# A change to a kernel

A Trainium2 kernel in Tile. Each change is traced through the code before it is run; then its result is given, and at the end why.

## The inputs

From the reference program:

~~~python
kernel_name = 'mk_xattn_ffn_d4_seqx_r8_c1eb67'
~~~

The reference program's inputs, by name, type and shape:

~~~text
x: float32 [4, 256, 256]
ctx_2048: float32 [4, 1601, 256]
pos_BxS2: int32 [4, 1601]
itok_BxS_4096_4607: int32 [4, 256]
L0_xattn_W_qkv: float32 [768, 256]
L0_xattn_W_o: float32 [256, 256]
L0_xattn_beta_q: float32 []
L0_xattn_beta_k: float32 []
L0_xattn_gate: float32 []
L0_xattn_log_tau: float32 []
L0_ffn_W1: float32 [8, 256, 512]
L0_ffn_b1: float32 [8, 512]
L0_ffn_W2: float32 [8, 512, 512]
L0_ffn_b2: float32 [8, 512]
L0_ffn_W3: float32 [8, 512, 256]
L0_ffn_b3: float32 [8, 256]
L0_ffn_Wg: float32 [256, 8]
L0_ffn_bg: float32 [8]
L1_xattn_Wq: float32 [2048, 256]
L1_xattn_Wk: float32 [512, 256]
L1_xattn_Wv: float32 [512, 256]
L1_xattn_Wo: float32 [256, 2048]
L1_xattn_q_norm_w: float32 [128]
L1_xattn_k_norm_w: float32 [128]
L1_ffn_weight: float32 [256, 256]
L1_ffn_scale_weight: float32 [256]
L1_ffn_bias: float32 [256]
L2_xattn_q_w: float32 [256, 256]
L2_xattn_q_b: float32 [256]
L2_xattn_k_w: float32 [256, 256]
L2_xattn_k_b: float32 [256]
L2_xattn_v_w: float32 [256, 256]
L2_xattn_v_b: float32 [256]
L2_xattn_k_img_w: float32 [256, 256]
L2_xattn_k_img_b: float32 [256]
L2_xattn_v_img_w: float32 [256, 256]
L2_xattn_v_img_b: float32 [256]
L2_xattn_o_w: float32 [256, 256]
L2_xattn_o_b: float32 [256]
L2_xattn_norm_q_w: float32 [256]
L2_xattn_norm_k_w: float32 [256]
L2_xattn_norm_k_img_w: float32 [256]
L2_ffn_Wg: float32 [256, 8]
L2_ffn_W1: float32 [8, 256, 352]
L2_ffn_W3: float32 [8, 256, 352]
L2_ffn_W2: float32 [8, 352, 256]
L2_ffn_sw1: float32 [256, 352]
L2_ffn_sw3: float32 [256, 352]
L2_ffn_sw2: float32 [352, 256]
L3_xattn_Wq: float32 [256, 2048]
L3_xattn_Wk: float32 [256, 512]
L3_xattn_Wv: float32 [256, 512]
L3_xattn_Wo: float32 [2048, 256]
L3_xattn_q_norm_w: float32 [128]
L3_xattn_k_norm_w: float32 [128]
L3_ffn_w_gate: float32 [256, 8]
L3_ffn_w_gate_up: float32 [8, 256, 256]
L3_ffn_w_down: float32 [8, 128, 256]
L3_ffn_w_sh_gate_up: float32 [256, 1024]
L3_ffn_w_sh_down: float32 [512, 256]
~~~

## The kernel

This version passes the check below. Parts that the changes do not touch are left out, as marked.

~~~python
import math
from contextlib import ExitStack, contextmanager
import concourse.bass as bass
import concourse.tile as tile
from concourse import mybir
from concourse._compat import with_exitstack
from concourse.masks import make_identity, make_upper_triangular
F32 = mybir.dt.float32
I32 = mybir.dt.int32
AF = mybir.ActivationFunctionType
ALU = mybir.AluOpType
AX = mybir.AxisListType
P = 128
B = 4
S = 256
D = 256
NC_ = 2
NJ = B * S // P
NCTX = 1601
IMG = 257
TXT = NCTX - IMG
E = 8
TOPK0 = 54
KVH, GRP, HD = 4, 4, 128
# ... lines 25 to 32 left out
LOWEST = -3.4e38
MAGIC = 12582912.0
PI = math.pi
PI_IN = 3.1415925
PI2_A = 6.28125
PI2_B = 0.0019340515136718750
PI2_C = 2.0 * PI - PI2_A - PI2_B
# ... lines 40 to 42 left out
def kernel_body(ctx: ExitStack, tc: tile.TileContext, A, out: bass.AP):
    nc = tc.nc
    pp = ctx.enter_context(tc.tile_pool(name="persist", bufs=1))
    sm = ctx.enter_context(tc.tile_pool(name="small", bufs=4))
    pools = {}
    def ps_tile(shape, tag):
        return pools["ps"].tile(shape, F32, tag=tag, name=tag, bufs=pools[tag])
    def ps_sc():
        return ps_tile([P, 2, 512], "sc")
    def ps_tr():
        return ps_tile([P, 512], "tr")
    def ps_acc():
        return ps_tile([P, 512], "acc")
# ... lines 56 to 65 stand in the diff
                    )
            yield
    def wslot():
        return pools["w"].tile([P, 4096], F32, tag="w", name="w")
    turn = [0]
    def evac(o, i, engines="av"):
        e = engines[turn[0] % len(engines)]
        turn[0] += 1
        if e == "v":
            nc.vector.tensor_copy(o, i)
        else:
            nc.scalar.copy(o, i)
    X = [pp.tile([P, D], F32, tag=f"x{j}", name=f"x{j}") for j in range(NJ)]
# ... lines 79 to 82 left out
    ident = pp.tile([P, P], F32, tag="ident", name="ident")
    make_identity(nc, ident)
    mhalf = pp.tile([P, E], F32, tag="mhalf", name="mhalf")
    nc.gpsimd.memset(mhalf, -0.5)
    revi = pp.tile([P, E], F32, tag="revi", name="revi")
    nc.gpsimd.iota(revi, [[-1, E]], base=E, channel_multiplier=0, allow_small_or_imprecise_dtypes=True)
    cst = pp.tile([P, 72], F32, tag="cst", name="cst")
    nc.sync.dma_start(cst, A["consts"])
    hmask, invf = cst[:, 0:8], cst[:, 8:72]
    def rsqrt(dst, src, mul, eps, n, k):
        t = small([P, E], "rsq_t")
        nc.vector.tensor_scalar(t[:n, :k], src, mul, eps, ALU.mult, ALU.add)
        nc.gpsimd.tensor_tensor(dst, t[:n, :k], mhalf[:n, :k], ALU.pow)
# ... lines 96 to 102 stand in the diff
                for tt in range(2):
                    j = hf * 4 + pr * 2 + tt
                    st = small([P, 6], "bnst")
                    nc.vector.bn_stats(st, X[j])
                    mv = small([P, 2], "bnmv")
                    nc.vector.bn_aggr(mv, st)
                    rstd = small([P, 1], "rstd")
                    rsqrt(rstd, mv[:, 1:2], 1.0, 1e-5, P, 1)
                    xl = nat[j] if nat is not None else small([P, D], "xl", 2)
                    nc.vector.tensor_scalar(xl, X[j], mv[:, 0:1], rstd, ALU.subtract, ALU.mult)
                    for c in range(NC_):
                        nc.tensor.transpose(pv[:, c, tt * P : (tt + 1) * P], xl[:, c * P : (c + 1) * P], ident)
# ... lines 115 to 123 left out
    def residual(j, ps):
        nc.vector.tensor_tensor(X[j], ps, X[j], ALU.add)
    def bc(ap, n):
        return ap.unsqueeze(2).to_broadcast([P, NJ, n])
    def router(pool, xT, wg, bias=None):
        ps = ps_acc()
        pv = ps[:, 0 : NJ * E].rearrange("p (j e) -> p j e", e=E)
# ... lines 131 to 133 left out
        lg = pool.tile([P, NJ, E], F32, tag="lg", name="lg")
# ... lines 135 to 138 left out
        mx = small([P, NJ], "rt_mx")
# ... lines 140 to 145 left out
        pr = pool.tile([P, NJ, E], F32, tag="probs", name="probs")
        nc.vector.tensor_tensor(pr, lg, bc(s, E), ALU.mult)
        return pr
    def first_max(pool, p, tag):
        mx = small([P, NJ], tag + "_m")
        nc.vector.tensor_reduce(mx, p, AX.X, ALU.max)
        oh = pool.tile([P, NJ, E], F32, tag=tag, name=tag)
# ... lines 153 to 155 left out
        nc.vector.tensor_reduce(w, oh, AX.X, ALU.max)
        nc.vector.tensor_tensor(oh, oh, bc(w, E), ALU.is_equal)
        return mx, oh
    def top2(pool, p):
        m1, o1 = first_max(pool, p, "oh1")
        rest = pool.tile([P, NJ, E], F32, tag="rest", name="rest")
        nc.vector.scalar_tensor_tensor(
            rest.rearrange("p j e -> p (j e)"), o1.rearrange("p j e -> p (j e)"), -2.0,
            p.rearrange("p j e -> p (j e)"), ALU.mult, ALU.add,
        )
        m2, o2 = first_max(pool, rest, "oh2")
# ... lines 167 to 173 stand in the diff
        rounds = -(-TOPK0 // 8)
        PIECES = [(0, 512), (512, 512), (1024, 512), (1536, NCTX - 1536)]
        with (
            tc.tile_pool(name="l0a", bufs=2) as pool,
            tc.tile_pool(name="l0a1", bufs=1) as one,
            tc.manual_schedule(engines={ET.PE, ET.Activation, ET.DVE, ET.Pool}),
        ):
            w = one.tile([P, 1024], F32, tag="w", name="w")
            nc.sync.dma_start(w, A["l0a_w"])
            wq = w[:, 0:512].rearrange("p (c o) -> p c o", c=NC_)
            wo = w[:, 512:1024].rearrange("p (c o) -> p c o", c=NC_)
# ... lines 185 to 187 left out
            def fetch(b):
                t = pool.tile([P, NC_, NCTX], F32, tag="ctxT", name="ctxT")
                for o, n in PIECES if b == 0 else [(0, NCTX)]:
                    nc.sync.dma_start(t[:, :, o : o + n], A["ctxT"][b][:, :, o : o + n])
                cn = pool.tile([P, len(ch), D], F32, tag="cn", name="cn")
                nc.sync.dma_start(
                    cn[:, 0:full, :], A["ctx"][b, 0 : full * P, :].rearrange("(c p) d -> p c d", p=P)
                )
                nc.sync.dma_start(cn[0 : NCTX - full * P, full, :], A["ctx"][b, full * P :, :])
                state[b] = dict(ctxT=t, cn=cn)
            fetch(0)
# ... lines 199 to 204 stand in the diff
            def coefficient():
                nc.scalar.activation(al, sc4[:, 0:1], AF.Exp, scale=-1.0)
                nc.scalar.activation(tau, sc4[:, 1:2], AF.Exp)
                nc.vector.tensor_scalar_add(al, al, 1.0)
                nc.vector.reciprocal(al, al)
                nc.vector.tensor_scalar(coef, al, -1.0, 1.0, ALU.mult, ALU.add)
                nc.vector.tensor_tensor(coef, coef, sc4[:, 3:4], ALU.mult)
                nc.vector.tensor_tensor(al, al, sc4[:, 2:3], ALU.mult)
                nc.vector.tensor_tensor(coef, coef, al, ALU.add)
                nc.vector.tensor_scalar(coef, coef, D**-0.5, tau, ALU.mult, ALU.mult)
            def normed(b):
                xls = []
                def stats():
                    for j in (2 * b, 2 * b + 1):
                        st = small([P, 6], "bnst")
                        nc.vector.bn_stats(st, X[j])
                        mv = small([P, 2], "bnmv")
                        nc.vector.bn_aggr(mv, st)
                        rstd = small([P, 1], "rstd")
                        rsqrt(rstd, mv[:, 1:2], 1.0, 1e-5, P, 1)
                        xls.append((mv, rstd))
                def scale():
                    for i, j in enumerate((2 * b, 2 * b + 1)):
                        mv, rstd = xls[i]
                        xl = small([P, D], "xl", 2)
                        nc.vector.tensor_scalar(xl, X[j], mv[:, 0:1], rstd, ALU.subtract, ALU.mult)
                        xls[i] = xl
                def queries():
                    ps = ps_tr()
                    pv = ps.rearrange("p (c t) -> p c t", c=NC_)
# ... lines 235 to 237 left out
                    xT = pool.tile([P, NC_, S], F32, tag="xT", name="xT", bufs=1)
                    nc.scalar.copy(xT, pv)
                    ps = ps_acc()
                    pv = ps.rearrange("p (c t) -> p c t", c=NC_)
# ... lines 242 to 253 left out
                sc = pool.tile([P, NCTX], F32, tag="sc", name="sc", bufs=3)
# ... lines 255 to 294 left out
            def finish(i):
                nc.vector.scalar_tensor_tensor(
                    X[i], state.pop(("out", i))[:, :D], state["s", i], X[i], ALU.mult, ALU.add
                )
            stats, scale, queries = normed(0)
# ... lines 300 to 303 left out
            scores(0)
            for i in range(NJ):
                b, tt = divmod(i, 2)
                if tt == 0 and b and b + 1 < B:
                    fetch(b + 1)
                if tt == 0 and b + 1 < B:
                    stats, scale, queries = normed(b + 1)
                    stats()
                sc = state["sc", i]
                m8 = small([P, rounds, 8], "m8", 2)
                work = pool.tile([P, NCTX], F32, tag="work", name="work", bufs=1)
# ... lines 315 to 326 stand in the diff
                        if i:
                            use(i - 1)
                        if tt == 0 and b + 1 < B:
                            scale()
                            queries()
                        if i + 1 < NJ:
                            scores(i + 1)
                last = TOPK0 - 1
                thr = m8[:, last // 8, last % 8 : last % 8 + 1]
                s = small([P, 1], "s0")
# ... lines 337 to 435 stand in the diff
        nch = len(ch)
        lead = S // P if rope else 0
        W = nch * 32
        lens = [sum(max(0, min(32, n - 32 * r)) for _, n in ch) for r in range(4)]
        pairs = [ch[i : i + 2] for i in range(0, nch, 2)]
        units = B * KVH
        steps = [(u, tt, pr) for u in range(units) for tt in range(2) for pr in range(2)]
        ET = mybir.EngineType
        with (
            tc.tile_pool(name=key, bufs=2) as pool,
            tc.tile_pool(name=key + "1", bufs=1) as one,
            tc.manual_schedule(engines={ET.PE, ET.Activation, ET.DVE, ET.Pool}),
        ):
            if not rope:
                nw = one.tile([P, 2, HD], F32, tag="nw", name="nw")
# ... lines 451 to 461 left out
            todo = {}
            def at(slot, phase, *fs):
                todo.setdefault((slot, phase), []).extend(fs)
            def weights(u):
                kv = u % KVH
                w = pool.tile([P, 1536], F32, tag="w", name="w")
                wo = pool.tile([P, GRP, D], F32, tag="wo", name="wo", bufs=3)
                wq = w[:, 0:1024].rearrange("p (c o) -> p c o", c=NC_)
                wkv = w[:, 1024:1536].rearrange("p (c o) -> p c o", c=NC_)
                for t, n in ((wkv, "_wkv"), (wq, "_wq")):
                    nc.sync.dma_start(t, A[key + n].rearrange("p (c h o) -> p c h o", c=NC_, h=KVH)[:, :, kv, :])
                nc.sync.dma_start(wo, A[key + "_wo"].rearrange("p (k h o) -> p k h o", k=KVH, h=GRP)[:, kv])
                state[u] = dict(wq=wq, wkv=wkv, wo=wo)
# ... lines 475 to 482 left out
                def fetch():
                    if c0 >= lead:
                        v["x"] = pool.tile([P, NC_, 2 * P], F32, tag="cx", name="cx", bufs=4)
                        nc.sync.dma_start(v["x"][:, :, 0 : m * n], A["ctxT"][b, :, :, o : o + m * n])
                    if rope:
                        v["tab"] = pool.tile([P, 2, 2, HD], F32, tag="tab", name="tab", bufs=4)
                        nc.sync.dma_start(v["tab"][:, 0:m], tabs[b][:, c0 : c0 + m])
# ... lines 490 to 517 left out
                def transpose():
                    v["tr"] = ps_tr()
                    for i in range(m):
                        nc.tensor.transpose(v["tr"][:, i * P : i * P + n], v["k"][:n, i, :], ident[:n, :n])
# ... lines 522 to 552 left out
                def fetch():
                    if rope:
                        v["tab"] = pool.tile([P, 2, HD], F32, tag="tabq", name="tabq")
                        nc.sync.dma_start(v["tab"], tabs[b][:, nch + tt])
# ... lines 557 to 586 left out
                def transpose():
                    v["tr"] = ps_tr()
                    for g in range(GRP):
                        nc.tensor.transpose(v["tr"][:, g * P : (g + 1) * P], v["q"][:, g, :], ident)
# ... lines 591 to 594 left out
            def scores(i, q):
                u, tt, pr = steps[i]
                st = state[u]
# ... lines 598 to 600 left out
                if q % 2 == 0:
                    pes.append(pool.tile([P, 4, W], F32, tag="pe", name="pe", bufs=4))
                pe = pes[q // 2]
                made = []
                for a in range(2):
                    sc = scs[turn_sc[0] % 3]
# ... lines 607 to 615 left out
                def rest():
                    for sc, w, top, s in made:
                        nc.vector.tensor_reduce(top, sc, AX.X, ALU.max, negate=True)
                        nc.scalar.activation(w, sc, AF.Exp, bias=top, accum_out=s)
                return rest
            def combine(i):
                pes, ms = state.pop(steps[i])
                v = {}
                t = 4 * i
                def turn():
                    tr = ps_tr()
                    for k in range(2):
                        nc.tensor.transpose(tr[0:8, k * P : (k + 1) * P], ms[:, k, :], ident)
                    v["m"], v["s"] = (tr[0:8, k * P : (k + 1) * P].rearrange("p (r t) -> p r t", r=4) for k in range(2))
                def top():
                    v["top"] = small([P, 32], "top", 2)[0:8]
                    nc.vector.tensor_reduce(v["top"], v["m"].rearrange("p r t -> p t r"), AX.X, ALU.min)
                    v["f"] = small([P, 4, 32], "f", 2)[0:8]
                    nc.vector.tensor_tensor(v["f"], v["top"].unsqueeze(1).to_broadcast([8, 4, 32]), v["m"], ALU.subtract)
                    nc.scalar.activation(v["f"], v["f"], AF.Exp)
                def total():
                    fs = small([P, 4, 32], "fs", 2)[0:8]
                    nc.vector.tensor_tensor(fs, v["f"], v["s"], ALU.mult)
                    nc.vector.tensor_reduce(v["top"], fs.rearrange("p r t -> p t r"), AX.X, ALU.add)
                    nc.vector.reciprocal(v["top"], v["top"])
                    nc.vector.tensor_tensor(v["f"], v["f"], v["top"].unsqueeze(1).to_broadcast([8, 4, 32]), ALU.mult)
                    v["tr"] = ps_tr()
                    nc.tensor.transpose(v["tr"][:, 0:8], v["f"].rearrange("p r t -> p (r t)"), ident[0:8, 0:8])
                def scale(g):
                    if g == 0:
                        v["fac"] = small([P, 8], "fac", 2)
                        nc.vector.tensor_copy(v["fac"], v["tr"][:, 0:8])
                    for a in range(4):
                        w = pes[g][:, a, :]
                        nc.gpsimd.tensor_scalar(w, w, v["fac"][:, g * 4 + a : g * 4 + a + 1], 1.0, ALU.mult, ALU.mult)
                def blocks(g):
                    if g == 0:
# ... lines 653 to 664 left out
            def values(i):
# ... lines 666 to 669 left out
                def part(q):
                    if q == 0:
                        v["ps"] = ps_acc()
                    V, PT = state[u]["V"], state[steps[i]]
# ... lines 674 to 723 left out
    def linear(xT):
        with tc.tile_pool(name="l1f", bufs=1) as one:
# ... lines 726 to 730 left out
            ws = one.tile([P, NC_, D], F32, tag="ws", name="ws")
# ... lines 732 to 738 left out
    def image_text(xT):
        ch = chunks(NCTX)
        nch = len(ch)
# ... lines 742 to 749 left out
        ET = mybir.EngineType
        with (
            tc.tile_pool(name="l2a", bufs=2) as pool,
            tc.tile_pool(name="l2a1", bufs=1) as one,
            tc.manual_schedule(engines={ET.PE, ET.Activation, ET.DVE, ET.Pool}),
        ):
# ... lines 756 to 801 left out
            def fetch(b):
                state[b] = dict(
                    ctxT=load_ctxT(b),
                    KT=pool.tile([P, G4, NCTX], F32, tag="KT", name="KT"),
                    QT=pool.tile([P, G4, S], F32, tag="QT0", name="QT0"),
                )
# ... lines 808 to 817 left out
                    v["kb"] = pool.tile([P, D], F32, tag="kb", name="kb")
                    nc.vector.tensor_tensor(v["kb"], v["ps"][:, :D], qp[:, 0, :], ALU.add)
# ... lines 820 to 825 left out
                def transpose():
                    v["tr"] = ps_tr().rearrange("p (g t) -> p g t", g=G4)
                    for g in range(G4):
                        nc.tensor.transpose(
                            v["tr"][:, g, :], Q[:, tt, g * 4 : g * 4 + 4, :].rearrange("p h d -> p (h d)"), ident
                        )
# ... lines 832 to 866 left out
                def transpose():
                    v["tr"] = ps_tr().rearrange("p (g t) -> p g t", g=G4)
                    for g in range(G4):
                        nc.tensor.transpose(
                            v["tr"][:, g, :n], v["kp"][:n, g * 4 : g * 4 + 4, :].rearrange("p h d -> p (h d)"),
                            ident[:n, :n],
                        )
# ... lines 874 to 876 left out
            def maxima(i, m):
                b, g = groups[i]
                KT, QT, Q = state[b]["KT"], state[b]["QT"], qpads[b % 2]
# ... lines 880 to 902 left out
                def transpose():
                    v["tr"] = ps_tr()
                    for tt in range(2):
                        nc.tensor.transpose(
                            v["tr"][:, tt * P : (tt + 1) * P],
                            qpads[b % 2][:, tt, g * 4 : g * 4 + 4, :].rearrange("p h d -> p (h d)"), ident,
                        )
# ... lines 910 to 914 left out
            def weights(i, k):
                b, g = groups[i]
                KT, QT = state[b]["KT"], state["QT", i]
# ... lines 918 to 949 left out
                def copy():
                    v["oS"] = pool.tile([P, 512], F32, tag="oS", name="oS", bufs=1)
                    nc.scalar.copy(v["oS"], state["acc"].rearrange("p k t -> p (k t)"))
                def transpose():
                    v["tr"] = ps_tr()
                    for q in range(4):
                        nc.tensor.transpose(v["tr"][:, q * P : (q + 1) * P], v["oS"][:, q * P : (q + 1) * P], ident)
# ... lines 957 to 977 left out
                def turn():
                    v["tr"] = ps_tr()
                    for tt in range(2):
                        for c in range(NC_):
                            k = tt * NC_ + c
                            nc.tensor.transpose(
                                v["tr"][:, k * P : (k + 1) * P], state["ob"][:, tt, c * P : (c + 1) * P], ident
                            )
# ... lines 986 to 1040 left out
        n, wd = dst.shape[0], math.prod(dst.shape[1:])
# ... lines 1042 to 1046 left out
    def capacity_moe(xT, nat):
        with (
            tc.tile_pool(name="l2f", bufs=2) as pool,
            tc.tile_pool(name="l2f1", bufs=1) as one,
        ):
            wg = one.tile([P, NC_, E], F32, tag="wg", name="wg")
# ... lines 1053 to 1061 left out
            tri = one.tile([P, P], F32, tag="tri", name="tri")
            make_upper_triangular(nc, tri, val=1.0, diag=True)
            ones = one.tile([P, P], F32, tag="ones", name="ones")
# ... lines 1065 to 1074 left out
            place = one.tile([P, NJ, E], F32, tag="place", name="place")
# ... lines 1076 to 1145 left out
    def shared_moe(xT):
        with (
            tc.tile_pool(name="l3f", bufs=2) as pool,
            tc.tile_pool(name="l3f1", bufs=1) as one,
        ):
            wg = one.tile([P, NC_, E], F32, tag="wg", name="wg")
# ... lines 1152 to 1160 left out
            m1, m2, comb = top2(one, probs)
# ... lines 1162 to 1174 left out
            for gus, downs, e in parts:
                for hf in range(2):
# ... lines 1177 to 1183 left out
                    for t in range(4):
                        j = hf * 4 + t
                        ps = ps_tr()
                        for i, wd in enumerate(downs):
                            nc.tensor.matmul(
                                ps[:, :D], acts[:, i, t * P : (t + 1) * P], wd, start=(i == 0), stop=(i == len(downs) - 1)
                            )
                        if e is None:
                            residual(j, ps[:, :D])
                            nc.sync.dma_start(out[j * P : (j + 1) * P, :], X[j])
                        else:
                            nc.vector.scalar_tensor_tensor(
                                X[j], ps[:, :D], comb[:, j, e : e + 1], X[j], ALU.mult, ALU.add
                            )
# ... lines 1198 to 1206 stand in the diff
        linear(layernorm())
    with rings(0, sc=3, tr=1, acc=1):
        image_text(layernorm())
    with rings(3):
        with tc.tile_pool(name="nat", bufs=1) as natp:
            nat = [natp.tile([P, D], F32, tag=f"nat{j}", name=f"nat{j}") for j in range(NJ)]
            capacity_moe(layernorm(nat), nat)
    with rings(0, sc0=1, sc1=1, sc2=1, tr=4, acc=1):
        gqa(layernorm(), "l3a")
    with rings(3):
        shared_moe(layernorm())
# ... lines 1218 to 1259 left out
    both = lambda p: cat([g(p[0]).T, g(p[1]).T], 1)
# ... lines 1261 to 1292 left out
~~~

## The check

Each version is built for the chip and then run in the instruction-level simulator with its race detector on. The run must end, and the outputs must be finite and agree with the reference within bounds. A version can fail by a data race, a semaphore race, a deadlock, NaN or inf, wrong values, a read of memory that it has not written, or a refusal by the build. The simulator fills memory that was never written with NaN and refuses most reads of bytes that still belong to an earlier tile. Tile gives a tile its slot at its first write; tiles of one tag take their slots in the order in which the code first writes them, while other ready work may be reordered; a deadlock over slots is found when the kernel is built.

## Change 1, to the kernel above

~~~diff
--- before.py
+++ after.py
@@ -56,10 +56,10 @@
     def small(shape, tag, bufs=4):
         return sm.tile(shape, F32, tag=tag, name=tag, bufs=bufs)
     @contextmanager
-    def rings(n, **banks):
+    def rings(n, x=2, **banks):
         pools.update(banks or dict(sc=2, tr=2, acc=2))
         with ExitStack() as st:
-            for k, bufs, space in (("w", n, "SB"), ("c", 1, "SB"), ("ps", 2, bass.MemoryType.PSUM)):
+            for k, bufs, space in (("w", n, "SB"), ("c", 1, "SB"), ("x", x, "SB"), ("ps", 2, bass.MemoryType.PSUM)):
                 if bufs:
                     pools[k] = st.enter_context(
                         tc.tile_pool(name=k + "pool", bufs=bufs, space=getattr(bass.MemoryType, space))
@@ -96,7 +96,7 @@
     def layernorm(nat=None):
         halves = []
         for hf in range(2):
-            xt = pp.tile([P, NC_, 512], F32, tag="xlnT", name="xlnT", bufs=2)
+            xt = pools["x"].tile([P, NC_, 512], F32, tag="xlnT", name="xlnT", bufs=2)
             for pr in range(2):
                 ps = ps_tr()
                 pv = ps.rearrange("p (c t) -> p c t", c=NC_)
@@ -167,7 +167,7 @@
         nc.vector.tensor_tensor(o1, o1, o2, ALU.add)
         nc.vector.tensor_tensor(o1, o1, p, ALU.mult)
         return m1, m2, o1
-    def topk_attention():
+    def topk_attention(sending):
         ET = mybir.EngineType
         ch = chunks(NCTX)
         full = NCTX // P
@@ -199,6 +199,11 @@
             for j in range(2, NJ):
                 load_x(j)
             fetch(1)
+            r, batch = sending()
+            todo = {}
+            for b in range(B - 1):
+                for at, part in zip(((2, 4), (2, 5), (3, -1), (3, 1), (3, 6)), batch(b)):
+                    todo[2 * b + at[0], at[1]] = part
             al = one.tile([P, 1], F32, tag="al", name="al")
             tau = one.tile([P, 1], F32, tag="tau", name="tau")
             coef = one.tile([P, 1], F32, tag="coef", name="coef")
@@ -315,12 +320,17 @@
                 pe = pool.tile([P, NCTX], F32, tag="pe", name="pe")
                 state["pe", i] = pe
                 src = sc
-                for r in range(rounds):
-                    nc.vector.max(m8[:, r, :], src)
-                    if r < rounds - 1:
-                        nc.vector.match_replace(work, m8[:, r, :], src, LOWEST)
+                todo.get((i, -1), lambda: None)()
+                for q in range(rounds):
+                    nc.vector.max(m8[:, q, :], src)
+                    if q < rounds - 1:
+                        nc.vector.match_replace(work, m8[:, q, :], src, LOWEST)
                         src = work
-                    if r == 0:
+                    if q == 4 and i:
+                        finish(i - 1)
+                    if q:
+                        todo.get((i, q), lambda: None)()
+                    if q == 0:
                         nm = small([P, 1], "nm")
                         nc.vector.tensor_scalar_mul(nm, m8[:, 0, 0:1], -1.0)
                         nc.scalar.activation(pe, sc, AF.Exp, bias=nm)
@@ -337,99 +347,373 @@
                 nc.vector.scalar_tensor_tensor(pe, sc, thr, pe, ALU.is_ge, ALU.mult, accum_out=s)
                 nc.vector.reciprocal(s, s)
                 state["s", i] = s
-                if i:
-                    finish(i - 1)
             use(NJ - 1)
             finish(NJ - 1)
-    def dense_moe(xT, tabs):
+        r["last"] = batch(B - 1)
+        return r
+    ROOM = B * S
+    MORE = (2 * ROOM - E) // P
+    def sort_constants(pool):
+        def table(shape, pattern, base, tag):
+            t = pool.tile(shape, F32, tag=tag, name=tag)
+            nc.gpsimd.iota(t, pattern, base=base, channel_multiplier=0, allow_small_or_imprecise_dtypes=True)
+            return t
+        k = dict(
+            before=table([P, E], [[ROOM, E]], -1, "k_before"),
+            first=table([P, E], [[ROOM, E]], P, "k_first"),
+            step=table([P, E - 1], [[P, E - 1]], P, "k_step"),
+            expert=table([P, E], [[1, E]], 0, "k_expert"),
+            more=table([P, MORE], [[1, MORE]], 0, "k_more"),
+            tri8=table([P, E, E], [[1, E], [-1, E]], 0, "k_tri8"),
+        )
+        nc.vector.tensor_scalar(k["tri8"], k["tri8"], 0.0, 1.0, ALU.is_ge, ALU.mult)
+        k["tri"] = pool.tile([P, P], F32, tag="k_tri", name="k_tri")
+        make_upper_triangular(nc, k["tri"], val=1.0, diag=True)
+        k["ones"] = pool.tile([P, P], F32, tag="k_ones", name="k_ones")
+        nc.gpsimd.memset(k["ones"], 1.0)
+        return k
+    def send_to_experts(pool, k, XS):
+        wg = pool.tile([P, NC_, E], F32, tag="wg", name="wg")
+        nc.sync.dma_start(wg, A["l0f_wg"])
+        bg = pool.tile([P, E], F32, tag="bg", name="bg")
+        nc.sync.dma_start(bg, A["l0f_bg"].partition_broadcast(P))
+        z = pool.tile([P, 2048], F32, tag="zero", name="zero")
+        nc.gpsimd.memset(z, 0.0)
+        rows = XS.shape[0]
+        for o in range(0, rows, ROOM):
+            n = min(ROOM, rows - o)
+            nc.sync.dma_start(
+                XS[o : o + n, :].rearrange("(p r) d -> p (r d)", p=P), z[:, 0 : n // P * D]
+            )
+        r = dict(
+            top=pool.tile([P, 2, NJ], F32, tag="top", name="top"),
+            comb=pool.tile([P, NJ, E], F32, tag="comb", name="comb"),
+            row=pool.tile([P, B, 2, 2], I32, tag="row", name="row"),
+            cum=None,
+        )
+        def batch(b):
+            js = (2 * b, 2 * b + 1)
+            v = {}
+            def t3(tag, bufs=2):
+                return small([P, 2, E], tag, bufs)
+            def bc2(ap):
+                return ap.unsqueeze(2).to_broadcast([P, 2, E])
+            def stats():
+                v["st"] = []
+                for j in js:
+                    st = small([P, 6], "bnst")
+                    nc.vector.bn_stats(st, X[j])
+                    mv = small([P, 2], "bnmv")
+                    nc.vector.bn_aggr(mv, st)
+                    rstd = small([P, 1], "rstd")
+                    rsqrt(rstd, mv[:, 1:2], 1.0, 1e-5, P, 1)
+                    v["st"].append((mv, rstd))
+            def logits():
+                v["nat"] = []
+                for i, j in enumerate(js):
+                    mv, rstd = v["st"][i]
+                    xl = pool.tile([P, D], F32, tag="nat", name="nat", bufs=4)
+                    nc.vector.tensor_scalar(xl, X[j], mv[:, 0:1], rstd, ALU.subtract, ALU.mult)
+                    v["nat"].append(xl)
+                ps = ps_tr()
+                pv = ps.rearrange("p (c t) -> p c t", c=NC_)
+                for i, xl in enumerate(v["nat"]):
+                    for c in range(NC_):
+                        nc.tensor.transpose(pv[:, c, i * P : (i + 1) * P], xl[:, c * P : (c + 1) * P], ident)
+                xT = pool.tile([P, NC_, S], F32, tag="rxT", name="rxT")
+                nc.scalar.copy(xT, pv)
+                v["lg"] = ps_acc()[:, 0 : 2 * E].rearrange("p (i e) -> p i e", i=2)
+                for i in range(2):
+                    for c in range(NC_):
+                        nc.tensor.matmul(
+                            v["lg"][:, i, :], xT[:, c, i * P : (i + 1) * P], wg[:, c, :],
+                            start=(c == 0), stop=(c == NC_ - 1),
+                        )
+            def exps():
+                lg = t3("r_lg")
+                nc.vector.tensor_tensor(lg, v["lg"], bg.unsqueeze(1).to_broadcast([P, 2, E]), ALU.add)
+                mx = small([P, 2], "r_mx", 2)
+                nc.vector.tensor_reduce(mx, lg, AX.X, ALU.max)
+                nc.vector.tensor_tensor(lg, lg, bc2(mx), ALU.subtract)
+                nc.scalar.activation(lg, lg, AF.Exp)
+                v["lg"] = lg
+            def best(p, m, tag):
+                nc.vector.tensor_reduce(m, p, AX.X, ALU.max)
+                oh = t3(tag)
+                nc.vector.tensor_tensor(oh, p, bc2(m), ALU.is_equal)
+                nc.vector.tensor_tensor(oh, oh, revi.unsqueeze(1).to_broadcast([P, 2, E]), ALU.mult)
+                w = small([P, 2], tag + "w", 2)
+                nc.vector.tensor_reduce(w, oh, AX.X, ALU.max)
+                nc.vector.tensor_tensor(oh, oh, bc2(w), ALU.is_equal)
+                return oh
+            def ranks():
+                s = small([P, 2], "r_s", 2)
+                nc.vector.tensor_reduce(s, v["lg"], AX.X, ALU.add)
+                nc.vector.reciprocal(s, s)
+                p = v["lg"]
+                nc.vector.tensor_tensor(p, p, bc2(s), ALU.mult)
+                o1 = best(p, r["top"][:, 0, 2 * b : 2 * b + 2], "r_o1")
+                rest = t3("r_rest")
+                nc.vector.scalar_tensor_tensor(rest, o1, -2.0, p, ALU.mult, ALU.add)
+                o2 = best(rest, r["top"][:, 1, 2 * b : 2 * b + 2], "r_o2")
+                both = t3("r_both")
+                nc.vector.tensor_tensor(both, o1, o2, ALU.add)
+                cum = t3("r_cum", 3)
+                if r["cum"] is None:
+                    nc.vector.memset(cum[:, 0, :], 0.0)
+                else:
+                    nc.vector.tensor_copy(cum[:, 0, :], r["cum"])
+                nc.vector.tensor_tensor(cum[:, 1, :], cum[:, 0, :], both[:, 0, :], ALU.add)
+                v["rk"] = ps_acc()[:, 0 : 2 * E].rearrange("p (i e) -> p i e", i=2)
+                nc.tensor.matmul(
+                    v["rk"].rearrange("p i e -> p (i e)"), k["tri"], both.rearrange("p i e -> p (i e)"),
+                    start=True, stop=False,
+                )
+                nc.tensor.matmul(
+                    v["rk"].rearrange("p i e -> p (i e)"), k["ones"], cum.rearrange("p i e -> p (i e)"),
+                    start=False, stop=True,
+                )
+                nx = small([P, E], "r_next", 2)
+                nc.vector.tensor_tensor(nx, cum[:, 1, :], both[:, 1, :], ALU.add)
+                r["cum"] = nx
+                nc.vector.tensor_tensor(r["comb"][:, 2 * b : 2 * b + 2, :], both, p, ALU.mult)
+                v["o"] = (o1, o2)
+            def send():
+                at = t3("r_at")
+                nc.vector.tensor_tensor(at, v["rk"], k["before"].unsqueeze(1).to_broadcast([P, 2, E]), ALU.add)
+                f = small([P, 2, 2], "r_f", 2)
+                for c, oh in enumerate(v["o"]):
+                    nc.vector.tensor_tensor(oh, oh, at, ALU.mult)
+                    nc.vector.tensor_reduce(f[:, c, :], oh, AX.X, ALU.add)
+                nc.vector.tensor_copy(r["row"][:, b], f)
+                for c in range(2):
+                    for i in range(2):
+                        ins = nc.gpsimd.indirect_dma_start(
+                            XS[:, :], bass.IndirectOffsetOnAxis(ap=r["row"][:, b, c, i : i + 1], axis=0),
+                            v["nat"][i], None,
+                        ).ins
+                        tc.declare_no_dep(ins, group="rows", reason="no two tokens have the same row of an expert")
+                        tc.add_to_no_dep_group("rows", ins)
+            return stats, logits, exps, ranks, send
+        return r, batch
+    def sparse_moe(r, k, XS, YS, tabs):
+        ET = mybir.EngineType
+        NT = E + MORE
         with (
+            tc.tile_pool(name="l0w", bufs=1) as wpool,
             tc.tile_pool(name="l0f", bufs=2) as pool,
             tc.tile_pool(name="l0f1", bufs=1) as one,
+            tc.manual_schedule(engines={ET.PE, ET.Activation, ET.DVE, ET.Pool}),
         ):
-            wg = one.tile([P, NC_, E], F32, tag="wg", name="wg")
-            nc.sync.dma_start(wg, A["l0f_wg"])
-            bg = one.tile([P, E], F32, tag="bg", name="bg")
-            nc.sync.dma_start(bg, A["l0f_bg"].partition_broadcast(P))
+            W = wpool.tile([P, E * 4096], F32, tag="w", name="w")
+            for e in range(E):
+                nc.sync.dma_start(W[:, e * 4096 : (e + 1) * 4096], A["l0f_w"][e])
             b12 = one.tile([P, 2, E, 4], F32, tag="b12", name="b12")
             nc.sync.dma_start(b12, A["l0f_b12"])
-            b3 = one.tile([P, E, D], F32, tag="b3", name="b3")
-            nc.sync.dma_start(b3, A["l0f_b3"].partition_broadcast(P))
-            probs = router(one, xT, wg, bg)
-            _, _, comb = top2(one, probs)
-            angles = rope_tables(pool, tabs)
-            for e in range(E):
-                if e % 2:
+            b3 = one.tile([E, D], F32, tag="b3", name="b3")
+            nc.sync.dma_start(b3, A["l0f_b3"])
+            angles = rope_tables(one, tabs)
+            for f in r["last"]:
+                f()
+            ps = ps_acc()
+            nc.tensor.matmul(ps[:, 0:E], k["ones"], r["cum"], start=True, stop=True)
+            cnt = small([P, E], "d_cnt", 1)
+            nc.vector.tensor_copy(cnt, ps[:, 0:E])
+            over = small([P, E, E - 1], "d_over", 1)
+            nc.vector.tensor_tensor(
+                over, cnt.unsqueeze(2).to_broadcast([P, E, E - 1]),
+                k["step"].unsqueeze(1).to_broadcast([P, E, E - 1]), ALU.is_gt,
+            )
+            nc.vector.tensor_reduce(cnt, over, AX.X, ALU.add)
+            upto = small([P, E], "d_upto", 1)
+            t8 = small([P, E, E], "d_t8", 1)
+            nc.vector.tensor_tensor(t8, k["tri8"], cnt.unsqueeze(1).to_broadcast([P, E, E]), ALU.mult)
+            nc.vector.tensor_reduce(upto, t8, AX.X, ALU.add)
+            oh = one.tile([P, MORE, E], F32, tag="d_oh", name="d_oh")
+            g = one.tile([P, MORE, E], F32, tag="d_g", name="d_g")
+            wide = [P, MORE, E]
+            more = k["more"].unsqueeze(2).to_broadcast(wide)
+            nc.vector.tensor_tensor(oh, more, upto.unsqueeze(1).to_broadcast(wide), ALU.is_ge)
+            ex = small([P, MORE], "d_ex", 1)
+            nc.vector.tensor_reduce(ex, oh, AX.X, ALU.add)
+            nc.vector.tensor_tensor(
+                oh, k["expert"].unsqueeze(1).to_broadcast(wide), ex.unsqueeze(2).to_broadcast(wide), ALU.is_equal
+            )
+            nc.vector.tensor_tensor(cnt, cnt, upto, ALU.subtract)
+            nc.vector.scalar_tensor_tensor(cnt, cnt, float(P), k["first"], ALU.mult, ALU.add)
+            nc.vector.scalar_tensor_tensor(
+                g, more, float(P), cnt.unsqueeze(1).to_broadcast(wide), ALU.mult, ALU.add
+            )
+            nc.vector.tensor_tensor(g, g, oh, ALU.mult)
+            row = small([P, MORE], "d_row", 1)
+            nc.vector.tensor_reduce(row, g, AX.X, ALU.add)
+            none = small([P, MORE], "d_none", 1)
+            nc.vector.tensor_scalar(none, ex, E - 0.5, float(E * ROOM), ALU.is_gt, ALU.mult)
+            nc.vector.tensor_tensor(row, row, none, ALU.add)
+            nc.vector.tensor_scalar(ex, ex, E - 1.0, 4096.0, ALU.min, ALU.mult)
+            ix = one.tile([P, 2, MORE], I32, tag="d_ix", name="d_ix")
+            nc.vector.tensor_copy(ix[:, 0, :], row)
+            nc.vector.tensor_copy(ix[:, 1, :], ex)
+            def registers(engine, which, top):
+                return nc.values_load_multi_w_load_instructions(
+                    ix[0:1, which, :], engines=[engine], min_val=0, max_val=top,
+                    skip_runtime_bounds_check_because="made from counts of tokens that add up to twice their number",
+                )[1]
+            rows = registers(ET.SP, 0, E * ROOM)
+            at_pe = registers(ET.PE, 1, (E - 1) * 4096)
+            at_dve = registers(ET.DVE, 1, (E - 1) * 4096)
+            bias = one.tile([P, 2, MORE, 4], F32, tag="d_b", name="d_b")
+            for layer in range(2):
+                t4 = one.tile([P, MORE, 4, E], F32, tag="d_t4", name="d_t4")
+                nc.vector.tensor_tensor(
+                    t4, oh.unsqueeze(2).to_broadcast([P, MORE, 4, E]),
+                    b12[:, layer].rearrange("p e c -> p c e").unsqueeze(1).to_broadcast([P, MORE, 4, E]), ALU.mult,
+                )
+                nc.vector.tensor_reduce(bias[:, layer], t4, AX.X, ALU.add)
+            cT = one.tile([E, NJ * P], F32, tag="cT", name="cT")
+            for h in range(2):
+                tr = ps_tr()
+                for q in range(4):
+                    nc.tensor.transpose(tr[0:E, q * P : (q + 1) * P], r["comb"][:, h * 4 + q, :], ident)
+                nc.scalar.copy(cT[:, h * 512 : (h + 1) * 512], tr[0:E, :])
+            for h in range(4):
+                ps = ps_acc()
+                for q in range(2):
+                    j = h * 2 + q
+                    nc.tensor.matmul(ps[:, q * D : (q + 1) * D], cT[:, j * P : (j + 1) * P], b3, start=True, stop=True)
+                for q in range(2):
+                    residual(h * 2 + q, ps[:, q * D : (q + 1) * D])
+            tiles = [{} for _ in range(NT)]
+            def place(t, T):
+                return T[t * ROOM : t * ROOM + P, :] if t < E else T[bass.ds(rows[t - E], P), :]
+            def fetch(t):
+                x = pool.tile([P, D], F32, tag="xs", name="xs", bufs=4)
+                nc.sync.dma_start(x, place(t, XS))
+                tiles[t]["x"] = x
+            def turn(t):
+                tr = ps_tr()
+                for c in range(NC_):
+                    nc.tensor.transpose(tr[:, c * P : (c + 1) * P], tiles[t]["x"][:, c * P : (c + 1) * P], ident)
+                xT = pool.tile([P, NC_, P], F32, tag="xsT", name="xsT")
+                nc.vector.tensor_copy(xT, tr[:, 0:D].rearrange("p (c t) -> p c t", c=NC_))
+                tiles[t]["h"] = xT
+            def weights(t):
+                if t < E:
+                    w12 = W[:, t * 4096 : t * 4096 + 3072]
+                else:
+                    w12 = pool.tile([P, 3072], F32, tag="wd", name="wd")
+                    nc.vector.tensor_copy(w12, W[:, bass.ds(at_dve[t - E], 3072)])
+                tiles[t]["w"] = [w12[:, 0:1024].rearrange("p (c h) -> p c h", c=2),
+                                 w12[:, 1024:3072].rearrange("p (c h) -> p c h", c=4)]
+            def layer(t, n):
+                v = tiles[t]
+                h, wt = v["h"], v["w"][n]
+                kc = wt.shape[1]
+                ps = ps_acc()
+                for hc in range(4):
+                    for q in range(kc):
+                        nc.tensor.matmul(
+                            ps[:, hc * P : (hc + 1) * P], wt[:, q, hc * P : (hc + 1) * P], h[:, q, :],
+                            start=(q == 0), stop=(q == kc - 1),
+                        )
+                nx = pool.tile([P, 4, P], F32, tag=f"h{n}", name=f"h{n}")
+                for hc in range(4):
+                    b = b12[:, n, t, hc : hc + 1] if t < E else bias[:, n, t - E, hc : hc + 1]
+                    nc.scalar.activation(nx[:, hc, :], ps[:, hc * P : (hc + 1) * P], AF.Gelu, bias=b)
+                v["h"] = nx
+            def last(t):
+                v = tiles[t]
+                ps = ps_acc()
+                for q in range(4):
+                    if t < E:
+                        o = t * 4096 + 3072 + q * D
+                        w3 = W[:, o : o + D]
+                    else:
+                        w3 = W[:, bass.ds(at_pe[t - E] + (3072 + q * D), D)]
+                    nc.tensor.matmul(ps[:, 0:D], v["h"][:, q, :], w3, start=(q == 0), stop=(q == 3))
+                y = pool.tile([P, D], F32, tag="y", name="y")
+                nc.vector.tensor_copy(y, ps[:, 0:D])
+                nc.sync.dma_start(place(t, YS), y)
+            fetch(0)
+            fetch(1)
+            turn(0)
+            for t in range(NT + 2):
+                if t + 2 < NT:
+                    fetch(t + 2)
+                if t + 1 < NT:
+                    turn(t + 1)
+                if t < NT:
+                    weights(t)
+                    layer(t, 0)
+                if t >= 2:
+                    last(t - 2)
+                if 1 <= t <= NT:
+                    layer(t - 1, 1)
+                if t >= 1:
                     next(angles, None)
-                w = wslot()
-                nc.sync.dma_start(w, A["l0f_w"][e])
-                w1 = w[:, 0:1024].rearrange("p (c h) -> p c h", c=2)
-                w2 = w[:, 1024:3072].rearrange("p (c h) -> p c h", c=4)
-                w3 = w[:, 3072:4096].rearrange("p (c h) -> p c h", c=4)
-                for hf in range(2):
-                    h = xT[hf]
-                    for layer, (wt, kc) in enumerate(((w1, 2), (w2, 4))):
-                        nx = pool.tile([P, 4, 512], F32, tag=f"h{layer}", name=f"h{layer}")
-                        for hc in range(4):
-                            ps = ps_acc()
-                            for k in range(kc):
-                                nc.tensor.matmul(
-                                    ps, wt[:, k, hc * P : (hc + 1) * P], h[:, k, :], start=(k == 0), stop=(k == kc - 1)
-                                )
-                            nc.scalar.activation(nx[:, hc, :], ps, AF.Gelu, bias=b12[:, layer, e, hc : hc + 1])
-                        h = nx
-                    for t in range(4):
-                        j = hf * 4 + t
-                        ps = ps_tr()
-                        for k in range(4):
-                            nc.tensor.matmul(
-                                ps[:, :D], h[:, k, t * P : (t + 1) * P], w3[:, k, :], start=(k == 0), stop=(k == 3)
-                            )
-                        cw = comb[:, j, e : e + 1]
-                        nc.vector.scalar_tensor_tensor(X[j], ps[:, :D], cw, X[j], ALU.mult, ALU.add)
-                        nc.vector.scalar_tensor_tensor(X[j], b3[:, e, :], cw, X[j], ALU.mult, ALU.add)
+            for _ in angles:
+                pass
+            for j in range(NJ):
+                b, i = divmod(j, 2)
+                for c in range(2):
+                    y = pool.tile([P, D], F32, tag="yg", name="yg", bufs=4)
+                    nc.gpsimd.indirect_dma_start(
+                        y, None, YS[:, :], bass.IndirectOffsetOnAxis(ap=r["row"][:, b, c, i : i + 1], axis=0)
+                    )
+                    nc.vector.scalar_tensor_tensor(X[j], y, r["top"][:, c, j : j + 1], X[j], ALU.mult, ALU.add)
     def rope_tables(pool, tabs):
         nch = tabs[0].shape[1] - S // P
         nw = pool.tile([P, 2, HD], F32, tag="rt_nw", name="rt_nw", bufs=1)
         nc.sync.dma_start(nw, A["l1a_nw"].partition_broadcast(P))
         nc.vector.tensor_scalar_mul(nw[:, 0, :], nw[:, 0, :], HD**-0.5)
+        def angle(b, c0, m, pf):
+            r = pool.tile([P, m * 64], F32, tag="ang_r", name="ang_r", bufs=3)
+            q = pool.tile([P, m * 64], F32, tag="ang_q", name="ang_q", bufs=3)
+            nc.vector.tensor_tensor(
+                r.rearrange("p (c f) -> p c f", c=m),
+                pf[:, c0 : c0 + m].unsqueeze(2).to_broadcast([P, m, 64]),
+                invf.unsqueeze(1).to_broadcast([P, m, 64]), ALU.mult,
+            )
+            nc.vector.tensor_scalar(q, r, 1.0 / (2.0 * PI), MAGIC, ALU.mult, ALU.add)
+            nc.vector.tensor_scalar_add(q, q, -MAGIC)
+            for part in (PI2_A, PI2_B, PI2_C):
+                nc.vector.scalar_tensor_tensor(r, q, -part, r, ALU.mult, ALU.add)
+            nc.vector.tensor_scalar(q, r, PI / 2, -2.0 * PI, ALU.is_gt, ALU.mult)
+            nc.vector.scalar_tensor_tensor(q, r, PI / 2, q, ALU.add, ALU.add)
+            for v in (r, q):
+                nc.vector.tensor_scalar(v, v, PI_IN, -PI_IN, ALU.min, ALU.max)
+            return r, q
+        def products(b, c0, m, r, q):
+            sin, cos = (v.rearrange("p (c f) -> p c f", c=m) for v in (r, q))
+            for w, m, at in ((nw[:, 1, :], m, c0), (nw[:, 0, :], S // P, nch)):
+                if at == nch and c0:
+                    break
+                tab = pool.tile([P, m, 2, HD], F32, tag=f"rt{m}", name=f"rt{m}", bufs=1)
+                for h in range(2):
+                    hs, other = slice(h * 64, h * 64 + 64), slice(64 - h * 64, 128 - h * 64)
+                    wb = [w[:, x].unsqueeze(1).to_broadcast([P, m, 64]) for x in (hs, other)]
+                    nc.gpsimd.tensor_tensor(tab[:, :, 0, hs], cos[:, 0:m], wb[0], ALU.mult)
+                    if h:
+                        nc.gpsimd.tensor_tensor(tab[:, :, 1, hs], sin[:, 0:m], wb[1], ALU.mult)
+                    else:
+                        nc.vector.scalar_tensor_tensor(tab[:, :, 1, hs], sin[:, 0:m], -1.0, wb[1], ALU.mult, ALU.mult)
+                nc.sync.dma_start(tabs[b][:, at : at + m], tab)
+        waiting = []
         for b in range(B):
-            pi = pool.tile([P, nch], I32, tag="pos_i", name="pos_i", bufs=1)
+            pi = pool.tile([P, nch], I32, tag="pos_i", name="pos_i", bufs=2)
             nc.sync.dma_start(pi, A["pos"][b])
-            pf = pool.tile([P, nch], F32, tag="pos_f", name="pos_f", bufs=1)
+            pf = pool.tile([P, nch], F32, tag="pos_f", name="pos_f", bufs=2)
+            yield
             nc.vector.tensor_copy(pf, pi)
             for c0 in range(0, nch, 5):
                 m = min(5, nch - c0)
-                r = pool.tile([P, m * 64], F32, tag="ang_r", name="ang_r")
-                q = pool.tile([P, m * 64], F32, tag="ang_q", name="ang_q")
-                nc.vector.tensor_tensor(
-                    r.rearrange("p (c f) -> p c f", c=m),
-                    pf[:, c0 : c0 + m].unsqueeze(2).to_broadcast([P, m, 64]),
-                    invf.unsqueeze(1).to_broadcast([P, m, 64]), ALU.mult,
-                )
-                nc.vector.tensor_scalar(q, r, 1.0 / (2.0 * PI), MAGIC, ALU.mult, ALU.add)
-                nc.vector.tensor_scalar_add(q, q, -MAGIC)
-                for part in (PI2_A, PI2_B, PI2_C):
-                    nc.vector.scalar_tensor_tensor(r, q, -part, r, ALU.mult, ALU.add)
-                nc.vector.tensor_scalar(q, r, PI / 2, -2.0 * PI, ALU.is_gt, ALU.mult)
-                nc.vector.scalar_tensor_tensor(q, r, PI / 2, q, ALU.add, ALU.add)
-                for v in (r, q):
-                    nc.vector.tensor_scalar(v, v, PI_IN, -PI_IN, ALU.min, ALU.max)
+                waiting.append((b, c0, m, *angle(b, c0, m, pf)))
+                yield
+                for v in waiting[-1][3:]:
                     nc.scalar.activation(v, v, AF.Sin)
-                sin, cos = (v.rearrange("p (c f) -> p c f", c=m) for v in (r, q))
-                for w, m, at in ((nw[:, 1, :], m, c0), (nw[:, 0, :], S // P, nch)):
-                    if at == nch and c0:
-                        break
-                    tab = pool.tile([P, m, 2, HD], F32, tag=f"rt{m}", name=f"rt{m}")
-                    for h in range(2):
-                        hs, other = slice(h * 64, h * 64 + 64), slice(64 - h * 64, 128 - h * 64)
-                        wb = [w[:, x].unsqueeze(1).to_broadcast([P, m, 64]) for x in (hs, other)]
-                        nc.gpsimd.tensor_tensor(tab[:, :, 0, hs], cos[:, 0:m], wb[0], ALU.mult)
-                        if h:
-                            nc.gpsimd.tensor_tensor(tab[:, :, 1, hs], sin[:, 0:m], wb[1], ALU.mult)
-                        else:
-                            nc.vector.scalar_tensor_tensor(tab[:, :, 1, hs], sin[:, 0:m], -1.0, wb[1], ALU.mult, ALU.mult)
-                    nc.sync.dma_start(tabs[b][:, at : at + m], tab)
-            yield
+                if len(waiting) > 1:
+                    products(*waiting.pop(0))
+        products(*waiting.pop(0))
     def gqa(xT, key, tabs=None):
         rope = tabs is not None
         ch = chunks(NCTX + (S if rope else 0))
@@ -1198,9 +1482,13 @@
     nch1 = len(chunks(NCTX + S)) + S // P
     dp = ctx.enter_context(tc.tile_pool(name="dram", bufs=1, space=bass.MemoryType.DRAM))
     tabs = [dp.tile([P, nch1, 2, HD], F32, tag=f"rope{b}", name=f"rope{b}") for b in range(B)]
-    with rings(3):
-        topk_attention()
-        dense_moe(layernorm(), tabs)
+    XS, YS = (dp.tile([E * ROOM + P, D], F32, tag=t, name=t) for t in ("xs", "ys"))
+    with tc.tile_pool(name="sort", bufs=1) as sortp:
+        k = sort_constants(sortp)
+        with rings(0, x=0, sc=2, tr=2, acc=2):
+            r = topk_attention(lambda: send_to_experts(sortp, k, XS))
+        with rings(0, x=0, tr=3, acc=5):
+            sparse_moe(r, k, XS, YS, tabs)
     with rings(0, sc0=1, sc1=1, sc2=1, tr=4, acc=1):
         gqa(layernorm(), "l1a", tabs)
     with rings(1):
~~~

### Trace

1. The diff, hunk by hunk.
 - `rings(n, x=2, **banks)` adds an SBUF pool "x".
 - `layernorm` takes `xlnT` from `pools["x"]` instead of `pp`.
 - `topk_attention(sending)` gets parts run from `todo`, keyed by (tile, round).
 - The round variable becomes `q`, and `finish(i - 1)` moves to round 4.
 - `sort_constants` and `send_to_experts` are new. They use pool "sort", iota tables, `zero`, `nat`, `rxT`, and scatters into `XS`.
 - `sparse_moe` replaces `dense_moe`: a resident `W`, a plan in `ix`, registers, and tiles through `xs`, `xsT`, `wd`, `h0`, `h1`, `y`, `yg`.
 - `rope_tables` is split into `angle` and `products`; `ang_r` and `ang_q` have 3 slots.
 - The driver allocates DRAM `XS` and `YS` and wraps both phases in `sortp`.

2. `rings` with `x=0`. The test `if bufs:` skips the pool, so `pools["x"]` is absent in the first two phases. Does anything there call `layernorm`? `topk_attention` uses `normed`, and `sparse_moe` takes no `xT`. The first `layernorm()` is the argument of `gqa`, inside `rings(0, sc0=1, ...)` with x=2. No stale pool is used.

3. PSUM. The first phase has sc=2 tiles of [P, 2, 512], which is 4 banks, plus tr=2 and acc=2: 8 banks. The second has 3 + 5 = 8 banks. Both fit exactly.

4. Ranks. `tri` holds ones for k <= m, so the first matmul gives an inclusive count within a tile. `ones` times `cum` adds earlier tiles: `cum[:, 0]` is the previous total and `cum[:, 1]` adds `both[:, 0]`. The first matmul has `start=True`, the second `start=False`, on the same 16 columns. `before` is 1024e - 1, so the first token of expert 2 gets 2048 - 1 + 1 = 2048. Rows stay below 8192 and are exact in fp32. `declare_no_dep` among the scatters is matched by distinct rows, since the two chosen experts differ and ranks differ.

5. Zero fill of `XS`. It has 8320 rows. Trips o=0..7168 have n=1024 and use z[:, 0:2048]; the trip o=8192 has n=128 and uses 256 columns. Every row is written before `fetch` reads padding.

6. Plan. `MORE` = (2048 - 8) // 128 = 15. `step` is 128..896, so a count of 300 gives 2 extra tiles. `tri8` is 1 where i >= j, making `upto` an inclusive prefix. For extra tile m, `ex` counts experts with upto <= m. The row is 1024e + 128(m - exclusive + 1), so the first extra of expert 0 is row 128. Unused tiles get ex=8, row 8192, and ex clipped to 7. The largest weight offset is 28672 + 3072 + 768 + 256 = 32768, the width of `W`. Can 15 extras be exceeded? The sum of (c - 1)/128 over non-empty experts stays below 16, which rules it out.

7. Bias term and gather. `cT` is [8, 1024] and `b3` is [8, 256], so K=8 matmuls add comb·b3. `comb` is `both * p`, which agrees with `top`. The gather reads only rows that real tiles wrote to `YS`.

8. `todo` slots. Batch 2 has keys (6,4), (6,5), (7,-1), (7,1), (7,6). `finish(5)` runs at (6,4) just before `stats` in the same position, so X[4] and X[5] are final. Batch 3 runs from `r["last"]` after the attention pools close; its `nat` and `rxT` live in `sortp`, which is still open.

9. SBUF in the second phase. Large new tiles stand together, so can they fit? Bytes per partition:
 - `l0w`: W is 8 × 4096 × 4 = 131072.
 - `l0f`: xs 4 × 1024 = 4096; xsT 2 × 1024 = 2048; wd 2 × 12288 = 24576; h0 2 × 2048 = 4096; h1 4096; y 2048; yg 4096. Sum 45056.
 - `l0f1`: b12 256; b3 1024; rt_nw 1024; ang_r 3 × 1280 = 3840; ang_q 3840; rt5 5 × 2 × 128 × 4 = 5120; rt2 2048; d_oh 480; d_g 480; d_ix 120; d_b 480; d_t4 15 × 4 × 8 × 4 = 1920; cT 4096; positions about 240. Sum about 24968.
 - `sort`, still open: zero 8192; nat 4 × 1024 = 4096; rxT 2048 (pool bufs 1); tri and ones 1024; tri8 256; comb 256; the other small tables about 400. Sum about 16270.
 
 These four give 131072 + 45056 + 24968 + 16270 = 217366.

10. The limit. The Trainium skill's SBUF page gives 224 KiB active per partition, less 16 KiB for DMA descriptor scratch, about 208 KiB = 212992 usable. The sum of step 9 is already 4374 above it. The gap is under 5 KiB, so the rest is added: `persist` holds X 8 × 1024 = 8192, ident 512, cst 288, mhalf and revi 64, giving 9056 and a total of 226422. `small` adds xl 2048, f and fs 2048, m8 448, d_over 224, d_t8 256 and many 32-byte slots with 4 buffers. Those named make 5024, for 231446. That exceeds even the bare 229376 of 224 KiB.

11. Could a scope reduce it? `sortp` encloses both phases, `pp` and `sm` last for the kernel, and `l0w`, `l0f` and `l0f1` open in one `with`. The attention pools are closed and not counted. `zero` is dead after the fill but is a tag of its own in `sort`, and tags do not share slots. Even with `zero` removed from the full total, 223254 is above 212992. Lines 79-82 are left out and could only add.

12. Remaining places. `rope_tables` holds at most two waiting chunks with 3 slots per tag, and each chunk's products come before the slot's third successor. `wd` has 2 slots: `last` reads W directly, and layer 1 of tile t-1 comes before `weights(t+1)`. The pending `h` tiles have two slots each, with h1 of tile t-2 read by `last` before `layer(t - 1, 1)` writes another. No cycle shows there.

13. Weighing. The routing arithmetic, the zero fill and the slot order hold on the printed lines. The space sum of the second phase passes the usable partition by about 18 KB, and this is met at allocation on every schedule. The forecast is that the build refuses the kernel for lack of SBUF space.

Verdict before the run: the build refuses it (chance of passing: 14 in 100).

### Result

The version was refused by the build.

~~~text
ValueError: Not enough space for pool "l0f1" with 24.40625 kb per partition, max_allocated=0 in MemoryType.SB. There was 1.5625 kb per partition left
  Pool allocated at kernel.py:505
  line 1578, in kernel: kernel_body(tc, args, out)
~~~

## Trying a fix

Steps 9 to 11 found this. The message's 24.40625 kb is the whole of `l0f1`; the 1.5625 kb is what earlier pools leave. A repair must free 23392 bytes: splitting `wd` gives 12288, moving `zero` 8192, and fewer `ang_r`, `ang_q` and `yg` slots 4608.

~~~diff
--- before.py
+++ after.py
@@ -200,5 +200,5 @@
                 load_x(j)
             fetch(1)
-            r, batch = sending()
+            r, batch = sending(one)
             todo = {}
             for b in range(B - 1):
@@ -373,10 +373,10 @@
         nc.gpsimd.memset(k["ones"], 1.0)
         return k
-    def send_to_experts(pool, k, XS):
+    def send_to_experts(pool, k, XS, short):
         wg = pool.tile([P, NC_, E], F32, tag="wg", name="wg")
         nc.sync.dma_start(wg, A["l0f_wg"])
         bg = pool.tile([P, E], F32, tag="bg", name="bg")
         nc.sync.dma_start(bg, A["l0f_bg"].partition_broadcast(P))
-        z = pool.tile([P, 2048], F32, tag="zero", name="zero")
+        z = short.tile([P, 2048], F32, tag="zero", name="zero")
         nc.gpsimd.memset(z, 0.0)
         rows = XS.shape[0]
@@ -598,15 +598,15 @@
                 nc.vector.tensor_copy(xT, tr[:, 0:D].rearrange("p (c t) -> p c t", c=NC_))
                 tiles[t]["h"] = xT
-            def weights(t):
+            def weights(t, n):
+                o, m, kc = ((0, 1024, 2), (1024, 2048, 4))[n]
                 if t < E:
-                    w12 = W[:, t * 4096 : t * 4096 + 3072]
+                    wt = W[:, t * 4096 + o : t * 4096 + o + m]
                 else:
-                    w12 = pool.tile([P, 3072], F32, tag="wd", name="wd")
-                    nc.vector.tensor_copy(w12, W[:, bass.ds(at_dve[t - E], 3072)])
-                tiles[t]["w"] = [w12[:, 0:1024].rearrange("p (c h) -> p c h", c=2),
-                                 w12[:, 1024:3072].rearrange("p (c h) -> p c h", c=4)]
+                    wt = pool.tile([P, m], F32, tag=f"wd{n}", name=f"wd{n}", bufs=1)
+                    nc.vector.tensor_copy(wt, W[:, bass.ds(at_dve[t - E] + o, m)])
+                return wt.rearrange("p (c h) -> p c h", c=kc)
             def layer(t, n):
                 v = tiles[t]
-                h, wt = v["h"], v["w"][n]
+                h, wt = v["h"], weights(t, n)
                 kc = wt.shape[1]
                 ps = ps_acc()
@@ -644,5 +644,4 @@
                     turn(t + 1)
                 if t < NT:
-                    weights(t)
                     layer(t, 0)
                 if t >= 2:
@@ -657,5 +656,5 @@
                 b, i = divmod(j, 2)
                 for c in range(2):
-                    y = pool.tile([P, D], F32, tag="yg", name="yg", bufs=4)
+                    y = pool.tile([P, D], F32, tag="yg", name="yg", bufs=2)
                     nc.gpsimd.indirect_dma_start(
                         y, None, YS[:, :], bass.IndirectOffsetOnAxis(ap=r["row"][:, b, c, i : i + 1], axis=0)
@@ -668,6 +667,6 @@
         nc.vector.tensor_scalar_mul(nw[:, 0, :], nw[:, 0, :], HD**-0.5)
         def angle(b, c0, m, pf):
-            r = pool.tile([P, m * 64], F32, tag="ang_r", name="ang_r", bufs=3)
-            q = pool.tile([P, m * 64], F32, tag="ang_q", name="ang_q", bufs=3)
+            r = pool.tile([P, m * 64], F32, tag="ang_r", name="ang_r", bufs=2)
+            q = pool.tile([P, m * 64], F32, tag="ang_q", name="ang_q", bufs=2)
             nc.vector.tensor_tensor(
                 r.rearrange("p (c f) -> p c f", c=m),
@@ -1487,5 +1486,5 @@
         k = sort_constants(sortp)
         with rings(0, x=0, sc=2, tr=2, acc=2):
-            r = topk_attention(lambda: send_to_experts(sortp, k, XS))
+            r = topk_attention(lambda short: send_to_experts(sortp, k, XS, short))
         with rings(0, x=0, tr=3, acc=5):
             sparse_moe(r, k, XS, YS, tabs)
~~~

The patch frees 25088 bytes against 23392, a margin of 1696. `wd0` and `wd1` have one slot each, but each copy waits only for the same layer of the tile before, which is earlier in PE order. `angle` reuses a slot after its `products`. `zero` is done before `l0a1` closes. The main risk is a second fault: a later phase short of space with the added `small` tags, or the runtime addressing, neither of which the refused build reached. Chance of passing: 66 in 100.

The patched version was refused by the build.

~~~text
ValueError: Not enough space for pool "l2a1" with 73.5 kb per partition, max_allocated=0 in MemoryType.SB. There was 72.875 kb per partition left
  Pool allocated at kernel.py:1036
  line 1577, in kernel: kernel_body(tc, args, out)
~~~

### A second try, on top of the first

The first fault is gone: `l0f1` now fits, and a later pool that it hid shows. `l2a1` needs 73.5 kb and finds 72.875 kb, so 0.625 kb or 640 bytes are missing. `image_text` has no changed line. Its `xlnT` only moved from `pp` to `pools["x"]`, 8192 bytes either way. But `sm` lasts for the whole kernel, and the change gave it new tags. The seven of `t3` hold 960 bytes, the other `r_` tags 384, the `d_` tags 736, together 2080. They serve the first two phases alone. A repair must let them end there: `r_` tags belong in the "sort" pool and `d_` tags in `l0f1`. That frees more than is missing and gives `small` back its old size for every later phase, not this one alone.

~~~diff
--- before.py
+++ after.py
@@ -395,6 +395,8 @@
             js = (2 * b, 2 * b + 1)
             v = {}
+            def held(shape, tag, bufs):
+                return pool.tile(shape, F32, tag=tag, name=tag, bufs=bufs)
             def t3(tag, bufs=2):
-                return small([P, 2, E], tag, bufs)
+                return held([P, 2, E], tag, bufs)
             def bc2(ap):
                 return ap.unsqueeze(2).to_broadcast([P, 2, E])
@@ -433,5 +435,5 @@
                 lg = t3("r_lg")
                 nc.vector.tensor_tensor(lg, v["lg"], bg.unsqueeze(1).to_broadcast([P, 2, E]), ALU.add)
-                mx = small([P, 2], "r_mx", 2)
+                mx = held([P, 2], "r_mx", 2)
                 nc.vector.tensor_reduce(mx, lg, AX.X, ALU.max)
                 nc.vector.tensor_tensor(lg, lg, bc2(mx), ALU.subtract)
@@ -443,10 +445,10 @@
                 nc.vector.tensor_tensor(oh, p, bc2(m), ALU.is_equal)
                 nc.vector.tensor_tensor(oh, oh, revi.unsqueeze(1).to_broadcast([P, 2, E]), ALU.mult)
-                w = small([P, 2], tag + "w", 2)
+                w = held([P, 2], tag + "w", 2)
                 nc.vector.tensor_reduce(w, oh, AX.X, ALU.max)
                 nc.vector.tensor_tensor(oh, oh, bc2(w), ALU.is_equal)
                 return oh
             def ranks():
-                s = small([P, 2], "r_s", 2)
+                s = held([P, 2], "r_s", 2)
                 nc.vector.tensor_reduce(s, v["lg"], AX.X, ALU.add)
                 nc.vector.reciprocal(s, s)
@@ -474,5 +476,5 @@
                     start=False, stop=True,
                 )
-                nx = small([P, E], "r_next", 2)
+                nx = held([P, E], "r_next", 2)
                 nc.vector.tensor_tensor(nx, cum[:, 1, :], both[:, 1, :], ALU.add)
                 r["cum"] = nx
@@ -482,5 +484,5 @@
                 at = t3("r_at")
                 nc.vector.tensor_tensor(at, v["rk"], k["before"].unsqueeze(1).to_broadcast([P, 2, E]), ALU.add)
-                f = small([P, 2, 2], "r_f", 2)
+                f = held([P, 2, 2], "r_f", 2)
                 for c, oh in enumerate(v["o"]):
                     nc.vector.tensor_tensor(oh, oh, at, ALU.mult)
@@ -514,4 +516,6 @@
             nc.sync.dma_start(b3, A["l0f_b3"])
             angles = rope_tables(one, tabs)
+            def small(shape, tag, bufs):
+                return one.tile(shape, F32, tag=tag, name=tag, bufs=bufs)
             for f in r["last"]:
                 f()
~~~

The 2080 bytes leave `sm`, against 640 missing, so `l2a1` should fit, and the later phases have the space they had before the change. In the first two phases the same bytes only change pools, so their totals stand. The local `small` in `sparse_moe` serves only `d_` tags. What remains is what no build has yet reached in the simulator: the runtime offsets, the indirect transfers and the one-slot `wd0` and `wd1`. Chance of passing: 75 in 100.

The patched version passed the check.

The pass confirms that both space shortfalls are gone; the patched version was not run on a chip. It cures the fault by shortening lifetimes and dropping slots, and leaves less room for overlap in the weight copies, `yg` and the angles. Most tiles of `l2a1` are on left-out lines, so its 73.5 kb is the message's figure and was not recounted. No hunk was tested alone. "A repair must let them end there" is too strong: any 640 bytes freed in the pools open with `l2a1` would do. "Their totals stand" is false for the first phase, which sheds 736.

## Why change 1 failed

Every SBUF pool open at one time has a share of the same partition, and the Trainium skill's SBUF page supplies the size. Before the change, each expert's weights passed through one of three 16384-byte slots of `wslot`, and the larger routing tiles sat in a pool that closed with its phase. The change keeps all of `W`, 131072 bytes, open beside `sort`, `l0f` and `l0f1`, and at `l0f1` the partition is 23392 bytes short.

The second fault follows a further rule: tags added to a kernel-long pool such as `sm` are charged to every phase, even one whose lines did not change.

On a chip. The build refuses this version, so no program exists and nothing reaches a chip.

The trace in hindsight. The forecast was right. Steps 9 and 10 decided it by the real cause. Recounted, 45056, 24968, 217366, 226422 and 231446 all hold as sums of the sizes given. With `d_ix` and the position tiles padded to 32-byte slots, `l0f1` is 24992 bytes, the message's 24.40625 KiB.

Step 13's "by about 18 KB" is low: its own sum gives 18454 bytes over 212992, against 23392 missing. Step 10 had counted only the `small` tags it named, and lines 79-82 were left out. The size of the position tiles, and the absence of an `rt` tag for a shorter last chunk, rested on 15 chunks. The helper `chunks` is not printed, but the message's 24.40625 KiB agrees with 15.

Step 11 noted that `sm` lasts for the kernel but did not carry its new tags into the later phases, so the shortage in `l2a1` went unseen until the first try. The refused build tested none of the routing, scatter and slot-order steps. The patched version ran with the routing and the scatter lines in place and passed; its slots for the weight copies and the angles differ from those step 12 read.

To carry over. When a change adds tiles or holds a pool open for longer, add every open SBUF pool in bytes, each slot padded to 32 bytes, including idle tags such as a zero source and those in kernel-long pools. Then repeat the sum for every other phase, since a tag added to a kernel-long pool takes space there too.
